# A change to a kernel

A Trainium2 kernel in Tile for eight cores. Each change is traced through the code before it is run; then its result is given, and at the end why.

## The inputs

From the reference program:

~~~python
kernel_name = 'mk_hybrid_d1_jaxref_r4_1b2991'
~~~

The reference program's inputs, by name, type and shape, before any split over the cores:

~~~text
L0_attn_a_x: bfloat16 [2, 1024, 1024]
L0_attn_a_w_attn: bfloat16 [3072, 1024]
L0_attn_a_w_proj: bfloat16 [1024, 1024]
L0_attn_a_adapter_wte: bfloat16 [10, 1024]
L0_attn_a_gating: bfloat16 [1]
L0_attn_b_Wqk_w: bfloat16 [256, 1024]
L0_attn_b_Wqk_b: bfloat16 [256]
L0_attn_b_Wv_w: bfloat16 [128, 1024]
L0_attn_b_Wv_b: bfloat16 [128]
L0_attn_b_Wo_w: bfloat16 [1024, 128]
L0_attn_b_Wo_b: bfloat16 [1024]
L0_ffn_W_base: bfloat16 [1024, 1024]
L0_ffn_b_base: bfloat16 [1024]
L0_ffn_W_router: bfloat16 [8, 1024]
L0_ffn_b_router: bfloat16 [8]
L0_ffn_lora_A: bfloat16 [8, 1024, 16]
L0_ffn_lora_B: bfloat16 [8, 16, 1024]
~~~

## The kernel

This version passes the check below.

~~~python
import numpy as np
from concourse import bass, mybir
from concourse.kernels.custom_comms.operand import DstId, remote_transfer
from concourse.libnrt import (
    PhysicalAddress,
    get_dma_mask_from_physical,
    logical_to_physical_core_id,
)
F32, BF, F16 = mybir.dt.float32, mybir.dt.bfloat16, mybir.dt.float16
AF = mybir.ActivationFunctionType
ALU = mybir.AluOpType
AX = mybir.AxisListType.X
POOL = mybir.EngineType.Pool
ARMS = 256
THRESH = 115200.0
ALL = [list(range(8))]
def input_shard_spec():
    return {"L0_attn_a_x": ("core_a", None, None)}
def _phys(arm, rank):
    lg = arm.logical % 128
    return logical_to_physical_core_id(
        lg - lg % 8 + rank, arm.node_id_4 & 1, trn_type="TRN2"
    )
def _mask(src, dst, taken, want):
    free = get_dma_mask_from_physical(src, dst) & ~taken
    mine = [e for e in range(16) if free >> e & 1][:want]
    assert len(mine) == want, (src, dst, hex(free))
    return sum(1 << e for e in mine)
def _send(dst_phys, engines, sem, src, dst):
    pa = PhysicalAddress.from_phys(dst_phys)
    return remote_transfer(
        dst_ids=[DstId(rid=pa.rid, pnc=pa.pnc)],
        dma_engine_mask=engines,
        remote_sem=sem,
        src=src,
        dst=dst,
    )
def _consts():
    ident = np.eye(128, dtype=np.float32)
    rot = np.zeros((128, 128), np.float32)
    for m in range(128):
        if m % 32 < 16:
            rot[m + 16, m] = -1.0
        else:
            rot[m - 16, m] = 1.0
    theta = 1.0 / 10000.0 ** (np.arange(0, 32, 2, dtype=np.float32) / 32)
    ang = np.arange(1024, dtype=np.float32)[None, :] * theta[np.arange(128) % 16][:, None]
    blk = (np.arange(128)[:, None] // 32 == np.arange(128)[None, :] // 32)
    onesrow = np.zeros((128, 128), np.float32)
    onesrow[::32] = 1.0
    c16 = np.concatenate([ident, rot, blk.astype(np.float32), onesrow, np.cos(ang), np.sin(ang)], 1)
    inv = np.tile(1.0 / np.arange(1, 9, dtype=np.float32), (128, 1))
    c32 = np.concatenate([ident, np.ones((128, 128), np.float32), inv], 1)
    return c16.astype(np.float16), c32.astype(np.float32)
def kernel(tc, ins, outs):
    nc = tc.nc
    I = {k.replace("L0_", ""): v for k, v in ins.items()}
    out = outs[0]
    c16n, c32n = _consts()
    c16d = nc.inline_tensor(c16n, name="c16")
    c32d = nc.inline_tensor(c32n, name="c32")
    mm = nc.tensor.matmul
    V, S, G, P = nc.vector, nc.scalar, nc.gpsimd, nc.tensor
    pid = nc.partition_id()
    grp = pid % 4
    x = I["attn_a_x"]
    from contextlib import ExitStack
    with ExitStack() as es:
        sb = es.enter_context(tc.sbuf_pool(name="sb", bufs=1))
        psum = {}
        def open_psum(name, nx=8):
            psum["nx"] = nx
            if "es" in psum:
                psum["es"].close()
            psum["es"] = ExitStack()
            psum["pool"] = psum["es"].enter_context(tc.psum_pool(name=name, bufs=1, reuse_waits="tile"))
        open_psum("psa")
        es.callback(lambda: psum["es"].close())
        es1 = ExitStack()
        s1 = es1.enter_context(tc.sbuf_pool(name="s1", bufs=1))
        wk = es1.enter_context(tc.sbuf_pool(name="wk1", bufs=2))
        def T(shape, dt, name):
            return sb.tile(shape, dt, name=name)
        def T1(shape, dt, name):
            return s1.tile(shape, dt, name=name)
        def W(shape, dt, tag, bufs=2):
            return wk.tile(shape, dt, name=tag, tag=tag, bufs=bufs)
        def PA(shape=(128, 512), dt=F32):
            return psum["pool"].tile(list(shape), dt, name="A", tag="A", bufs=2)
        def PB(shape=(128, 512), dt=F32):
            return psum["pool"].tile(list(shape), dt, name="B", tag="B", bufs=2)
        def PX(shape=(128, 512), dt=F32):
            return psum["pool"].tile(list(shape), dt, name="X", tag="X", bufs=psum["nx"])
        def PS():
            return psum["pool"].tile([128, 1024], F32, name="S", tag="S", bufs=2)
        c16 = T([128, 512], F16, "c16s")
        cs16 = T1([128, 2048], F16, "cs16")
        c32 = T([128, c32n.shape[1]], F32, "c32s")
        ident, rot = c16[:, 0:128], c16[:, 128:256]
        blk, onesr16 = c16[:, 256:384], c16[:, 384:512]
        cos, sin = cs16[:, 0:1024], cs16[:, 1024:2048]
        ident32, ones32, invk = c32[:, 0:128], c32[:, 128:256], c32[:, 256:264]
        hTa = T1([128, 8, 1024], F16, "hTa")
        waT = T1([128, 8, 768], BF, "waT")
        wan = s1.tile([128, 3, 2, 1024], BF, name="wan", tag="wan")
        xnn = [sb.tile([128, 4, 1024], BF, name=f"xn{h}", tag=f"xn{h}") for h in range(2)]
        xn = [xnn[t // 4][:, t % 4, :] for t in range(8)]
        wa = I["attn_a_w_attn"].rearrange("(s r) c -> s r c", s=3)
        xt_src = x[0]
        SY = nc.sync
        def load_x(t):
            SY.dma_start(out=xn[t], in_=xt_src[t * 128:(t + 1) * 128, :])
        def load_w(s):
            SY.dma_start(out=wan[:, s], in_=wa[s, bass.ds(grp * 256, 256), :].rearrange("(t p) c -> p t c", p=128))
        SY.dma_start(out=c16[:], in_=c16d[:, 0:512])
        load_x(0)
        load_x(1)
        load_x(2)
        load_w(1)
        load_x(3)
        load_w(0)
        SY.dma_start(out=cs16[:], in_=c16d[:, 512:2560])
        load_w(2)
        for t in range(4, 8):
            load_x(t)
        S.preload_act_table_set("natural_log_exp_and_others")
        wte = T1([10, 1024], BF, "wte")
        wr = T([8, 1024], BF, "wr")
        nc.sync.dma_start(out=wte[:], in_=I["attn_a_adapter_wte"][:, :])
        nc.sync.dma_start(out=wr[:], in_=I["ffn_W_router"][:, :])
        gat = T([128, 1], BF, "gat")
        nc.sync.dma_start(out=c32[:], in_=c32d[:, :])
        nc.sync.dma_start(out=gat[:], in_=I["attn_a_gating"][:].rearrange("(o n) -> o n", o=1).to_broadcast([128, 1]))
        wpT = sb.tile([128, 8, 1024], BF, name="wpT", tag="wpf")
        sb0 = sb
        wbT = T([128, 8, 1024], BF, "wbT")
        wqkr = T([128, 8, 256], BF, "wqkr")
        wvr = T([128, 8, 128], BF, "wvr")
        nc.sync.dma_start_transpose(out=wqkr[:], in_=I["attn_b_Wqk_w"][:, :])
        nc.sync.dma_start_transpose(out=wvr[:], in_=I["attn_b_Wv_w"][:, :])
        woN = T([128, 8, 128], BF, "woN")
        nc.sync.dma_start(out=woN[:], in_=I["attn_b_Wo_w"].rearrange("(t p) c -> p t c", p=128))
        bqk = T([1, 256], BF, "bqk")
        nc.sync.dma_start(out=bqk[:], in_=I["attn_b_Wqk_b"].rearrange("(o n) -> o n", o=1))
        bv = T([1, 128], BF, "bv")
        nc.sync.dma_start(out=bv[:], in_=I["attn_b_Wv_b"].rearrange("(o n) -> o n", o=1))
        nc.sync.dma_start_transpose(out=wpT[:], in_=I["attn_a_w_proj"][:, :])
        nc.sync.dma_start_transpose(out=wbT[:], in_=I["ffn_W_base"][:, :])
        xo = T([128, 2, 1024], BF, "xo")
        nc.sync.dma_start(
            out=xo[:], in_=x[0, bass.ds(grp * 256, 256), :].rearrange("(t p) c -> p t c", p=128)
        )
        lA = T([128, 8, 8, 16], BF, "lA")
        for c in range(8):
            nc.sync.dma_start(
                out=lA[:, c], in_=I["ffn_lora_A"][:, c * 128:(c + 1) * 128, :].rearrange("e p r -> p e r")
            )
        lB = T([128, 1024], BF, "lB")
        nc.sync.dma_start(out=lB[:], in_=I["ffn_lora_B"].rearrange("e r o -> (e r) o"))
        bb = T([128, 1024], BF, "bb")
        nc.sync.dma_start(out=bb[:], in_=I["ffn_b_base"].rearrange("(o n) -> o n", o=1).to_broadcast([128, 1024]))
        wob = T([128, 1024], BF, "wob")
        nc.sync.dma_start(out=wob[:], in_=I["attn_b_Wo_b"].rearrange("(o n) -> o n", o=1).to_broadcast([128, 1024]))
        brt = T([128, 8], BF, "brt")
        nc.sync.dma_start(out=brt[:], in_=I["ffn_b_router"].rearrange("(o n) -> o n", o=1).to_broadcast([128, 8]))
        identb = T([128, 128], BF, "identb")
        V.tensor_copy(identb[:], ident)
        blkf = T([128, 128], F32, "blkf")
        V.tensor_copy(blkf[:], blk)
        den_m = T([128, 1], F32, "den_m")
        V.tensor_reduce(den_m[:], ident.rearrange("p (j n) -> p j n", n=32)[:, :, 16], AX, ALU.add)
        id256 = T([128, 128], BF, "id256")
        V.tensor_scalar(id256[:], ident, 1.0 / 256.0, None, ALU.mult)
        onesrow = T([128, 128], BF, "onesrow")
        V.tensor_copy(onesrow[:], onesr16)
        oneb = T([128, 128], BF, "oneb")
        V.memset(oneb[:], 1.0)
        blk4 = T1([128, 32], BF, "blk4")
        V.tensor_copy(blk4[:], blk[:, 0:128:4])
        one1 = T([1, 256], BF, "one1")
        V.memset(one1[:], 1.0)
        eps = T([128, 1], F32, "eps")
        V.memset(eps[:], 1e-5)
        def rsqrt_eps(dst, var):
            S.activation(dst, var, AF.Ln, bias=eps[:])
            S.activation(dst, dst, AF.Exp, scale=-0.5)
        def bn(src, dst):
            st = W([128, 2, 6], F32, "bnst", 4)
            V.bn_stats(st[:, 0, :], src[:, 0:512])
            V.bn_stats(st[:, 1, :], src[:, 512:1024])
            V.bn_aggr(dst, st[:].rearrange("p a b -> p (a b)"))
        hhs, rss, mvs = {}, {}, {}
        def xstat(*ts):
            sts = []
            for n, t in enumerate(ts):
                st = W([128, 2, 6], F32, "bnst", 4)
                sts.append(st)
                mvs[t] = W([128, 2], F32, "mv1", 4)
                V.bn_stats(st[:, 0, :], xn[t][:, 0:512])
                if n:
                    xrstd(ts[n - 1], sts[n - 1])
                V.bn_stats(st[:, 1, :], xn[t][:, 512:1024])
            return lambda: xrstd(ts[-1], sts[-1])
        def xrstd(t, st):
            V.bn_aggr(mvs[t][:], st[:].rearrange("p a b -> p (a b)"))
            rss[t] = W([128, 1], F32, "rs1", 4)
            rsqrt_eps(rss[t][:], mvs[t][:, 1:2])
        def xnorm(t):
            hhs[t] = W([128, 1024], F16, "hh", 2)
            V.tensor_scalar(hhs[t][:], xn[t], mvs[t][:, 0:1], rss[t][:], ALU.subtract, ALU.mult)
        def xtr(t, evac, alloc):
            p = alloc((128, 1024), F16)
            for c in range(8):
                P.transpose(p[:, c * 128:(c + 1) * 128], hhs[t][:, c * 128:(c + 1) * 128], ident)
            evac(hTa[:, :, t * 128:(t + 1) * 128], p[:].rearrange("p (c n) -> p c n", c=8))
        def wtile(s, t, evac):
            p = (PA if s == 2 else PB)((128, 1024), BF)
            for c in range(8):
                P.transpose(p[:, c * 128:(c + 1) * 128], wan[:, s, t, c * 128:(c + 1) * 128], identb[:])
            col = s * 256 + t * 128
            evac(waT[:, :, col:col + 128], p[:].rearrange("p (c n) -> p c n", c=8))
        qT = T1([128, 2, 1024], F16, "qT")
        kT = T1([128, 2, 1024], F16, "kT")
        vv = T1([128, 8, 256], F16, "vv")
        qkp, qkb = {}, {}
        def qk_mm(h, which, i, half):
            col = which * 256 + i * 128
            cs = slice(512 * h, 512 * h + 512)
            key = (h, which, i)
            if half == 0:
                qkp[key] = PB()
            p = qkp[key]
            for c in range(4 * half, 4 * half + 4):
                mm(p[:], waT[:, c, col:col + 128], hTa[:, c, cs], start=(c == 0), stop=(c == 7))
            if half == 1:
                qkb[key] = W([128, 512], F16, "qb")
                (S.copy, V.tensor_copy)[h](qkb[key][:], p[:])
        def qk_rot(h, which, i):
            cs = slice(512 * h, 512 * h + 512)
            p, qb = qkp[h, which, i], qkb[h, which, i]
            mm(p[:], rot, qb[:], start=True, stop=True)
            t1 = W([128, 512], F16, "t1")
            V.tensor_tensor(t1[:], qb[:], cos[:, cs], ALU.mult)
            t2 = W([128, 512], F16, "t2")
            V.tensor_tensor(t2[:], p[:], sin[:, cs], ALU.mult)
            dst = (qT, kT)[which]
            V.tensor_tensor(dst[:, i, cs], t1[:], t2[:], ALU.add)
        def vproj(t):
            p = PB()
            ts = slice(t * 128, t * 128 + 128)
            for c in range(8):
                mm(p[:, 0:256], hTa[:, c, ts], waT[:, c, 512:768], start=(c == 0), stop=(c == 7))
            V.tensor_copy(vv[:, t, :], p[:, 0:256])
        wteT = T1([128, 8, 128], BF, "wteT")
        pas2 = [T1([128, 32, 32], F16, f"pa{h}") for h in range(2)]
        for z in (wteT, *pas2):
            G.memset(z[:], 0.0)
        EN = mybir.EngineType
        es.enter_context(tc.manual_schedule(engines={EN.PE, EN.Activation, EN.DVE, EN.Pool}))
        e1 = xstat(0, 1)
        xnorm(0)
        e1()
        e2 = xstat(2)
        xnorm(1)
        e2()
        xtr(0, S.copy, PA)
        xtr(1, S.copy, PA)
        wtile(1, 0, S.copy)
        e3 = xstat(3)
        xnorm(2)
        e3()
        wtile(1, 1, V.tensor_copy)
        xtr(2, S.copy, PA)
        xnorm(3)
        wtile(0, 0, V.tensor_copy)
        xtr(3, S.copy, PA)
        wtile(0, 1, V.tensor_copy)
        for half in range(2):
            qk_mm(0, 1, 0, half)
        for half in range(2):
            qk_mm(0, 0, 0, half)
        wtile(2, 0, V.tensor_copy)
        qk_rot(0, 1, 0)
        wtile(2, 1, S.copy)
        qk_rot(0, 0, 0)
        vproj(0)
        vproj(1)
        wrT = T([128, 8, 8], BF, "wrT")
        akb = T([128, 2, 128], F16, "akb")
        avb = T([128, 2, 128], F16, "avb")
        def adapter_kv():
            p = PB((128, 1024), BF)
            for c in range(8):
                P.transpose(p[:, c * 16:c * 16 + 10], wte[:, c * 128:(c + 1) * 128], identb[0:10, 0:10])
                P.transpose(p[:, 256 + c * 8:256 + c * 8 + 8], wr[:, c * 128:(c + 1) * 128], identb[0:8, 0:8])
            pv = p[:, 0:128].rearrange("p (c n) -> p c n", c=8)
            for j in range(4):
                V.tensor_copy(wteT[:, :, 32 * j:32 * j + 10], pv[:, :, 0:10])
            V.tensor_copy(wrT[:], p[:, 256:320].rearrange("p (c n) -> p c n", c=8))
        def adapter_k():
            for i in range(2):
                p = PB()
                for c in range(8):
                    mm(p[:, 0:128], waT[:, c, 256 + i * 128:384 + i * 128], wteT[:, c, :], start=(c == 0), stop=(c == 7))
                V.tensor_tensor(akb[:, i, :], p[:, 0:128], blk, ALU.mult)
        def adapter_v():
            p = PB()
            for c in range(8):
                mm(p[:, 0:256], wteT[:, c, :], waT[:, c, 512:768], start=(c == 0), stop=(c == 7))
            for i in range(2):
                V.tensor_tensor(avb[:, i, :], p[:, i * 128:(i + 1) * 128], blk, ALU.mult)
        ya = T1([128, 2, 1024], F16, "ya")
        ad = {}
        def adapter1(h):
            pa = pas2[h]
            sa = PB()
            for u in range(4):
                q0 = (4 * h + u) * 128
                for i in range(2):
                    mm(sa[:, (u * 2 + i) * 40:(u * 2 + i + 1) * 40], qT[:, i, q0:q0 + 128],
                       akb[:, i, :].rearrange("p (j n) -> p j n", n=32)[:, :, 0:10], start=True, stop=True)
            sv = sa[:, 0:320].rearrange("p (g n) -> p g n", n=10)
            mx = W([128, 32], F32, "amx", 1)
            V.tensor_reduce(mx[:], sv, AX, ALU.max)
            sx = W([128, 32, 10], F32, "asx", 1)
            V.tensor_tensor(sx[:], sv, mx[:].rearrange("p (g o) -> p g o", o=1).to_broadcast([128, 32, 10]), ALU.subtract)
            ex = W([128, 32, 10], F32, "aex", 2)
            S.activation(ex[:], sx[:], AF.Exp, scale=1.0 / 32.0)
            ad[h] = pa, ex
        def adapter2(h):
            pa, ex = ad[h]
            sm = W([128, 32], F32, "asm", 1)
            V.tensor_reduce(sm[:], ex[:], AX, ALU.add)
            rc = W([128, 32], F32, "arc", 1)
            V.reciprocal(rc[:], sm[:])
            rg = W([128, 32], F32, "arg", 1)
            V.tensor_scalar(rg[:], rc[:], gat[:, 0:1], None, ALU.mult)
            V.tensor_tensor(pa[:, :, 0:10], ex[:], rg[:].rearrange("p (g o) -> p g o", o=1).to_broadcast([128, 32, 10]), ALU.mult)
        def adapter3(h):
            pa, ex = ad[h]
            pat = PB((128, 1024), F16)
            for u in range(4):
                for i in range(2):
                    g0 = (u * 2 + i) * 4
                    P.transpose(pat[:, i * 512 + u * 128:i * 512 + (u + 1) * 128],
                                pa[:, g0:g0 + 4, :].rearrange("p g n -> p (g n)"), ident)
            pas = W([128, 1024], F16, "pas", 1)
            V.tensor_copy(pas[:], pat[:])
            ad[h] = pas
        def adapter4(h):
            pas = ad[h]
            for i in range(2):
                p = PB()
                mm(p[:], avb[:, i, :], pas[:, i * 512:(i + 1) * 512], start=True, stop=True)
                V.tensor_copy(ya[:, i, h * 512:(h + 1) * 512], p[:])
        yT = T([128, 4, 2, 256], F16, "yT")
        yA = T([128, 8, 256], F16, "yA")
        kvA = T([128, 4, 1024], F16, "kvA")
        def slow_tiles():
            slow = s1.tile([128, 6144], BF, name="slow", tag="wan")
            mwide, mrow = slow[:, 0:1920], slow[:, 3072:5120].rearrange("p (i q) -> p i q", i=2)
            mt = slow[:, 2048:3072].rearrange("p (t n) -> p t n", t=8)
            G.memset(mwide, 0.0)
            G.affine_select(
                mwide, mwide, pattern=[[-1, 1920]], compare_op=ALU.is_ge, fill=-1e30,
                base=896, channel_multiplier=1,
            )
            G.memset(mt, 0.0)
            return mwide, mt, T1([128, 16, 4], F32, "mxa"), mrow
        def max_pass(i, mwide, mt, mxa, mrow):
            for qt in range(8):
                L = (qt + 1) * 128
                for j in range(4):
                    r = slice(32 * j, 32 * j + 32)
                    s = PS()
                    for k0 in range(0, L, 512):
                        n = min(512, L - k0)
                        mm(s[:, k0:k0 + n], qT[r, i, qt * 128:qt * 128 + 128], kT[r, i, k0:k0 + n],
                           start=True, stop=True)
                    dm = W([128, 1024], BF, "dm", 2)
                    V.tensor_tensor_reduce(
                        dm[:, 0:L], s[:, 0:L], mwide[:, 896 - 128 * qt:896 - 128 * qt + L], 1.0, -1e30,
                        ALU.add, ALU.max, mxa[:, i * 8 + qt, j:j + 1],
                    )
            V.tensor_scalar(mt.rearrange("p t (j n) -> p t j n", n=32)[:, :, :, 0], mxa[:, i * 8:i * 8 + 8, :],
                            -1.0, None, ALU.mult)
            pt = PA((128, 1024), BF)
            for qt in range(8):
                P.transpose(pt[:, qt * 128:qt * 128 + 128], mt[:, qt, :], identb[:])
            V.tensor_copy(mrow[:, i, :], pt[:])
        def attn(i, Q, mrow):
            yp, dp = PA(), PA()
            nkb = 4 * Q + 4
            for kb in range(nkb):
                q0 = max(512 * Q, 128 * kb)
                w = 512 * (Q + 1) - q0
                o = q0 - 512 * Q
                ks = slice(kb * 128, kb * 128 + 128)
                pts = []
                for jj in range(2):
                    s = PS()
                    for j2 in range(2):
                        j = 2 * jj + j2
                        r = slice(32 * j, 32 * j + 32)
                        mm(s[:, j2 * 512:j2 * 512 + w], kT[r, i, ks], qT[r, i, q0:q0 + w], start=True, stop=False)
                        mm(s[:, j2 * 512:j2 * 512 + w], onesrow[r, :], mrow[r, i, q0:q0 + w], start=False, stop=True)
                    pt = W([128, 2, 512], BF, "pt", 7)
                    S.activation(pt[:, :, 0:w], s[:].rearrange("p (j q) -> p j q", j=2)[:, :, 0:w], AF.Exp,
                                 scale=float(32 ** -0.5))
                    if q0 == 128 * kb:
                        G.affine_select(pt[:, :, 0:128], pt[:, :, 0:128], pattern=[[0, 2], [1, 128]],
                                        compare_op=ALU.is_ge, fill=0.0, base=0, channel_multiplier=-1)
                    pts.append(pt)
                for lhs_ones, acc in ((False, yp), (True, dp)):
                    for j in range(4):
                        r = slice(32 * j, 32 * j + 32)
                        l = oneb[:, 0:32] if lhs_ones else vv[:, kb, i * 128 + 32 * j:i * 128 + 32 * j + 32]
                        mm(acc[r, o:512], l, pts[j // 2][:, j % 2, 0:w], start=(kb == 0), stop=(kb == nkb - 1))
            rc = W([128, 512], F32, "rc", 1)
            V.reciprocal(rc[:], dp[:])
            yn = W([128, 512], F32, "ys", 1)
            V.tensor_tensor(yn[:], yp[:], rc[:], ALU.mult)
            cs = slice(512 * Q, 512 * Q + 512)
            G.tensor_tensor(yT[:, 2 * Q:2 * Q + 2, i, :], yn[:].rearrange("p (d q) -> p d q", d=2),
                            ya[:, i, cs].rearrange("p (d q) -> p d q", d=2), ALU.add)
        def attn_fast(i, Q, fill, prev=None):
            nkb = 4 * Q + 4
            acc = []
            todo = []
            def av(kb, pts, o, w):
                for n in range(2):
                    for j in range(4):
                        vc = i * 128 + 32 * j
                        l = oneb[:, 0:32] if n else vv[:, kb, vc:vc + 32]
                        mm(acc[n][32 * j:32 * j + 32, o:512], l, pts[j // 2][:, j % 2, 0:w],
                           start=(kb == 0), stop=(kb == nkb - 1))
            for kb in range(nkb):
                q0 = max(512 * Q, 128 * kb)
                w = 512 * (Q + 1) - q0
                pts = []
                for jj in range(2):
                    s = PS()
                    for j2 in range(2):
                        r = slice(64 * jj + 32 * j2, 64 * jj + 32 * j2 + 32)
                        mm(s[:, j2 * 512:j2 * 512 + w], kT[r, i, kb * 128:kb * 128 + 128], qT[r, i, q0:q0 + w],
                           start=True, stop=True)
                    pt = W([128, 2, 512], BF, "pt", 7)
                    S.activation(pt[:, :, 0:w], s[:].rearrange("p (j q) -> p j q", j=2)[:, :, 0:w], AF.Exp,
                                 scale=float(32 ** -0.5))
                    if q0 == 128 * kb:
                        G.affine_select(pt[:, :, 0:128], pt[:, :, 0:128], pattern=[[0, 2], [1, 128]],
                                        compare_op=ALU.is_ge, fill=0.0, base=0, channel_multiplier=-1)
                    pts.append(pt)
                fill()
                fill()
                if kb == 0:
                    if prev:
                        prev()
                    acc += [PA(), PA()]
                    yp, dp = acc
                todo.append((kb, pts, q0 - 512 * Q, w))
                if len(todo) > 2:
                    av(*todo.pop(0))
            while todo:
                av(*todo.pop(0))
            yv = yT[:, 2 * Q:2 * Q + 2, i, :]
            def add_adapter(d=None):
                if d is None:
                    V.tensor_tensor(yv, yv, ya[:, i, 512 * Q:512 * Q + 512].rearrange("p (d q) -> p d q", d=2), ALU.add)
                else:
                    q0 = 512 * Q + 256 * d
                    V.tensor_tensor(yv[:, d], yv[:, d], ya[:, i, q0:q0 + 256], ALU.add)
            def unit_end(final=False):
                rc = W([128, 512], F32, "rc", 1)
                for d in range(2) if final else (None,):
                    qs = slice(0, 512) if d is None else slice(256 * d, 256 * d + 256)
                    S.activation(rc[:, qs], dp[:, qs], AF.Ln)
                    S.activation(rc[:, qs], rc[:, qs], AF.Exp, scale=-1.0)
                    if final:
                        V.tensor_tensor(yv[:, d], yp[:, qs], rc[:, qs], ALU.mult)
                        add_adapter(d)
                    else:
                        V.tensor_tensor(yv, yp[:].rearrange("p (d q) -> p d q", d=2), rc[:].rearrange("p (d q) -> p d q", d=2), ALU.mult)
            return unit_end, add_adapter
        woP = s1.tile([128, 8, 256], BF, name="woP", tag="wan")
        wqk2 = sb.tile([128, 2, 8, 8, 32], BF, name="wqk2", tag="xn0")
        wvo = sb.tile([128, 4096], BF, name="wvo", tag="xn1")
        wq2, wk2 = wqk2[:, 0], wqk2[:, 1]
        wv2 = wvo[:, 0:2048].rearrange("p (c h e) -> p c h e", c=8, h=8)
        woT = wvo[:, 2048:4096].rearrange("p (i o) -> p i o", i=2)
        bias2 = T([1, 3, 8, 32], BF, "bias2")
        def prep_wo():
            G.memset(woP[:], 0.0)
            G.tensor_copy(woP[:].rearrange("p t (h e) -> p t h e", e=32)[:, :, :, 0:16],
                          woN[:].rearrange("p t (h e) -> p t h e", e=16))
        def prep_woT(i):
            p = PB((128, 1024), BF)
            for t in range(8):
                P.transpose(p[:, t * 128:(t + 1) * 128], woP[:, t, i * 128:(i + 1) * 128], identb[:])
            V.tensor_copy(woT[:, i, :], p[:])
        def prep_qk(n):
            raw = wqkr[:].rearrange("p c (h e two) -> p (c h) e two", e=16, two=2)
            w2 = (wq2, wk2)[n]
            G.memset(w2, 0.0)
            G.tensor_copy(w2.rearrange("p c h e -> p (c h) e")[:, :, 0:16], raw[:, :, :, n])
        def prep_v():
            G.memset(wvo[:, 0:2048], 0.0)
            G.tensor_copy(wv2.rearrange("p c h e -> p (c h) e")[:, :, 0:16],
                          wvr[:].rearrange("p c (h e) -> p (c h) e", e=16))
        def prep_b():
            G.memset(bias2[:], 0.0)
            for n in range(2):
                G.tensor_copy(bias2[0:1, n, :, 0:16], bqk[0:1, :].rearrange("p (h e two) -> p h e two", e=16, two=2)[:, :, :, n])
            G.memset(bias2[0:1, 1:3, :, 16:17], -256.0)
            G.memset(bias2[0:1, 2, :, 16:17], 1.0)
            G.tensor_copy(bias2[0:1, 2, :, 0:16], bv[0:1, :].rearrange("p (h e) -> p h e", e=16))
        nmx = W([128, 2], F32, "nmx", 1)
        okf = T1([1, 1], mybir.dt.int32, "okf")
        sqs = {}
        def norm_sq(h):
            cs = slice(512 * h, 512 * h + 512)
            for n, m in enumerate((qT, kT)):
                sqs[h, n] = W([128, 2, 512], BF, "sq", 2)
                V.tensor_tensor(sqs[h, n][:], m[:, :, cs], m[:, :, cs], ALU.mult)
        def norm_max(h):
            p = PB()
            for n in range(4):
                mm(p[32 * n:32 * n + 32, :], blk4[:], sqs[h, n // 2][:, n % 2, :], start=True, stop=True)
            V.tensor_reduce(nmx[:, h:h + 1], p[:], AX, ALU.max)
        nm1 = W([128, 1], F32, "nm1", 1)
        def bound1():
            V.tensor_tensor(nm1[:], nmx[:, 0:1], nmx[:, 1:2], ALU.max)
        def bound2():
            p = PB()
            mm(p[0:1, 0:128], nm1[:], ident32, start=True, stop=True)
            nr = W([1, 128], F32, "nr", 1)
            V.tensor_copy(nr[:], p[0:1, 0:128])
            npr = W([1, 64], F32, "npr", 1)
            V.tensor_tensor(npr[:], nr[:, 0:64], nr[:, 64:128], ALU.mult)
            nx = W([1, 1], F32, "nx", 1)
            V.tensor_reduce(nx[:], npr[:], AX, ALU.max)
            V.tensor_scalar(okf[:], nx[:], THRESH, None, ALU.is_le)
        L = lambda f, *a: (lambda: f(*a))
        work = []
        def fill():
            if work:
                work.pop(0)()
        def drain():
            while work:
                work.pop(0)()
        evac4 = (V.tensor_copy, PB)
        def seq(*fs):
            return lambda: [f() for f in fs]
        def qkm(*a):
            return seq(L(qk_mm, *a, 0), L(qk_mm, *a, 1))
        def xst(t):
            xstat(t)()
        adds = []
        def unit(i, Q, prev):
            end, add = attn_fast(i, Q, fill, prev)
            adds.append(add)
            drain()
            return end
        work += [seq(L(vproj, 2), L(xst, 4)), seq(L(vproj, 3), L(xnorm, 4)), seq(qkm(0, 1, 1), L(xst, 5)),
                 seq(L(xtr, 4, *evac4), L(xnorm, 5)), seq(qkm(0, 0, 1), L(xst, 6)),
                 seq(L(qk_rot, 0, 1, 1), L(xtr, 5, *evac4)), L(xnorm, 6), seq(L(qk_rot, 0, 0, 1), L(xst, 7))]
        end = unit(0, 0, None)
        work += [seq(L(xtr, 6, *evac4), L(xnorm, 7)), L(vproj, 4), seq(L(vproj, 5), L(xtr, 7, *evac4)), L(vproj, 6), qkm(1, 0, 0),
                 qkm(1, 1, 0), seq(L(qk_rot, 1, 0, 0), L(vproj, 7)), L(qk_rot, 1, 1, 0)]
        end = unit(1, 0, end)
        nop = lambda: None
        work += [L(prep_wo), qkm(1, 0, 1), L(prep_qk, 1), qkm(1, 1, 1), seq(L(qk_rot, 1, 0, 1), L(prep_qk, 0)), L(qk_rot, 1, 1, 1),
                 L(adapter_kv), L(norm_sq, 0), L(adapter_k), L(adapter_v), L(norm_max, 0), L(adapter1, 0), nop, L(adapter2, 0), nop, L(adapter3, 0)]
        end = unit(0, 1, end)
        ec = ExitStack()
        cc = ec.enter_context(tc.collective(replica_groups=ALL, shared_outs=[yA[:], kvA[:]], sems=2, alternate_barrier_sems=True))
        work += [L(prep_b), seq(L(adapter4, 0), L(norm_sq, 1)), L(prep_v), L(adapter1, 1), seq(L(norm_max, 1), L(bound1)), adds[0],
                 L(adapter2, 1), L(bound2), adds[1], L(adapter3, 1), L(prep_woT, 0), L(adapter4, 1), L(prep_woT, 1), adds[2]]
        end = unit(1, 1, end)
        end(True)
        ok = nc.values_load(okf[:], min_val=0, max_val=1)
        with tc.If(ok == 0):
            st = slow_tiles()
            for i in range(2):
                max_pass(i, *st)
                for Q in range(2):
                    attn(i, Q, st[3])
        for arm in tc.SwitchCoreId([POOL], n=ARMS):
            me = arm.logical % 8
            g, ch = me % 4, me - me % 4
            src = _phys(arm, me)
            taken, tr = 0, []
            for d in range(4):
                dst = _phys(arm, ch + d)
                m = _mask(src, dst, taken, 4)
                taken |= m
                tr.append(_send(dst, m, cc.sems[0].sem, yT[:, d], yA[:, 2 * g:2 * g + 2, :]))
            cc.remote_dma_fused(tr)
        cc.wait_inc(cc.sems[0], 16, acquire=[yA[:]])
        es1.close()
        sb = es.enter_context(tc.sbuf_pool(name="s2", bufs=1, reuse_waits="tile"))
        wk = es.enter_context(tc.sbuf_pool(name="wk2", bufs=2, reuse_waits="tile"))
        def half(o):
            return slice(512 * o, 512 * o + 512)
        class Ln:
            def __init__(self, x, t):
                self.x, self.t = x[:, t, :], t
                self.st = W([128, 2, 6], F32, "bnst", 4)
            def stat(self, o):
                V.bn_stats(self.st[:, o, :], self.x[:, half(o)])
            def rstd(self):
                self.rstd1()
                self.rstd2()
            def rstd1(self):
                self.m2 = W([128, 2], F32, "m2", 2)
                self.rs = W([128, 1], F32, "rs", 2)
                self.nmr = W([128, 1], F32, "nmr", 2)
                V.bn_aggr(self.m2[:], self.st[:].rearrange("p a b -> p (a b)"))
                rsqrt_eps(self.rs[:], self.m2[:, 1:2])
            def rstd2(self):
                V.scalar_tensor_tensor(self.nmr[:], self.m2[:, 0:1], -1.0, self.rs[:], ALU.mult, ALU.mult)
            def norm(self, nv=640):
                self.h = W([128, 1024], F16, "h", 2)
                V.tensor_scalar(self.h[:, 0:nv], self.x[:, 0:nv], self.m2[:, 0:1], self.rs[:], ALU.subtract, ALU.mult)
                if nv < 1024:
                    S.activation(self.h[:, 640:1024], self.x[:, 640:1024], AF.Identity, bias=self.nmr[:], scale=self.rs[:])
            def tr(self, hT, second=S.copy):
                ts = slice(self.t * 128, self.t * 128 + 128)
                for o, cp in ((0, V.tensor_copy), (1, second)):
                    p = PX((128, 512), F16)
                    for c in range(4):
                        cc_ = slice((4 * o + c) * 128, (4 * o + c + 1) * 128)
                        P.transpose(p[:, c * 128:(c + 1) * 128], self.h[:, cc_], ident)
                    cp(hT[:, 4 * o:4 * o + 4, ts], p[:].rearrange("p (c n) -> p c n", c=4))
        class Ffn:
            def __init__(self, mmx, resid, xmid, xout):
                self.mmx, self.resid, self.xmid, self.xout = mmx, resid, xmid, xout
                self.hT = W([128, 8, 256], F16, "hT", 2)
                self.ln = [Ln(xmid, t) for t in range(2)]
                self.px, self.m, self.wx, self.hw, self.pb, self.xb = {}, {}, {}, {}, {}, {}
            def x(self, t, o):
                self.px[t, o] = PX()
                self.mmx(t, o, self.px[t, o][:])
            def xev(self, t, o, bias=True):
                V.tensor_tensor(self.xmid[:, t, half(o)], self.px[t, o][:], self.resid(t, o), ALU.add)
                if o == 1 and bias:
                    self.addb(t)
            def addb(self, t):
                if True:
                    self.xb[t] = W([128, 1024], F32, "xb", 2)
                    G.tensor_tensor(self.xb[t][:], self.xmid[:, t, :], bb[:], ALU.add)
            def proj(self, t):
                ts = slice(t * 128, t * 128 + 128)
                self.m[t] = m = PX()
                for c in range(8):
                    mm(m[:, 0:8], self.hT[:, c, ts], wrT[:, c, :], start=(c == 0), stop=(c == 7))
                for c in range(8):
                    mm(m[:, 128:256], lA[:, c].rearrange("p e r -> p (e r)"), self.hT[:, c, ts], start=(c == 0), stop=(c == 7))
            def router_steps(self, t):
                z = W([128, 8], F32, "z", 2)
                V.tensor_tensor(z[:], self.m[t][:, 0:8], brt[:], ALU.add)
                yield
                zs = W([128, 8], F32, "zs", 2)
                V.max(zs[:], z[:])
                yield
                cu = W([128, 8], F32, "cu", 2)
                V.tensor_tensor_scan(cu[:], ones32[:, 0:8], zs[:], 0.0, ALU.mult, ALU.add)
                yield
                tk = W([128, 8], F32, "tk", 2)
                V.scalar_tensor_tensor(tk[:], cu[:], -1.0, invk, ALU.add, ALU.mult)
                yield
                nt = W([128, 1], F32, "nt", 2)
                V.tensor_reduce(nt[:], tk[:], AX, ALU.max, negate=True)
                yield
                self.wx[t] = wx = W([128, 8, 16], F16, "wx", 2)
                V.tensor_scalar(wx[:], z[:].rearrange("p (e o) -> p e o", o=1).to_broadcast([128, 8, 16]), nt[:], 0.0,
                                ALU.add, ALU.max)
                yield
            def router(self, t):
                list(self.router_steps(t))
            def lora(self, t):
                m = self.m[t]
                mm(m[:, 256:384], self.wx[t][:].rearrange("p e r -> p (e r)"), ident, start=True, stop=True)
                wxT = W([128, 128], F32, "wxT", 2)
                S.copy(wxT[:], m[:, 256:384])
                self.hw[t] = W([128, 128], F16, "hw", 2)
                V.tensor_tensor(self.hw[t][:], m[:, 128:256], wxT[:], ALU.mult)
            def base(self, t, o, alloc=PX, cr=(0, 8)):
                if cr[0] == 0:
                    self.pb[t, o] = alloc()[:, 0:512]
                ts = slice(t * 128, t * 128 + 128)
                for c in range(*cr):
                    mm(self.pb[t, o], self.hT[:, c, ts], wbT[:, c, half(o)], start=(c == 0), stop=False)
            def out(self, t, o):
                mm(self.pb[t, o], self.hw[t][:], lB[:, half(o)], start=False, stop=True)
                V.tensor_tensor(self.xout(t, o), self.pb[t, o], self.xb[t][:, half(o)], ALU.add)
            def front_x(self):
                f, l0 = self, self.ln[0]
                f.x(0, 0)
                f.xev(0, 0)
                f.x(0, 1)
                l0.stat(0)
                f.xev(0, 1)
                l0.stat(1)
            def front_y(self, early=False):
                f, (l0, l1) = self, self.ln
                f.x(1, 0)
                f.xev(1, 0)
                if not early:
                    l0.rstd()
                f.x(1, 1)
                if not early:
                    l0.norm()
                l1.stat(0)
                if not early:
                    l0.tr(f.hT)
                f.xev(1, 1)
                l1.stat(1)
                f.proj(0)
                l1.rstd()
                f.base(0, 0)
                l1.norm()
                f.router(0)
                l1.tr(f.hT)
                f.lora(0)
                f.base(0, 1)
                f.out(0, 0)
        x1 = sb.tile([128, 2, 1024], F32, name="x1", tag="x13")
        x2 = T([128, 2, 1024], F32, "x2")
        def proj_a(t, o, p):
            for c in range(8):
                mm(p, yA[:, c, t * 128:(t + 1) * 128], wpT[:, c, half(o)], start=(c == 0), stop=(c == 7))
        open_psum("psd")
        f = Ffn(proj_a, lambda t, o: xo[:, t, half(o)], x1, lambda t, o: x2[:, t, half(o)])
        f.front_x()
        f.front_y()
        n2 = [Ln(x2, t) for t in range(2)]
        x2b = [W([128, 1024], F32, "xb", 2) for _ in range(2)]
        hT = W([128, 8, 256], F16, "hT", 2)
        q2 = T([128, 2, 256], F16, "q2")
        q2m = T([128, 2, 256], F16, "q2m")
        kv = T([128, 1024], F16, "kv")
        pkv = {}
        def qk2(n, w2, t0, nt, dst):
            if n not in pkv:
                pkv[n] = PX()
            p = pkv[n][:].rearrange("p (i q) -> p i q", i=2)
            ts = slice(t0 * 128, (t0 + nt) * 128)
            for i in range(2):
                for c in range(8):
                    mm(p[:, i, ts], w2[:, c, 4 * i:4 * i + 4, :].rearrange("p h e -> p (h e)"), hT[:, c, ts], start=(c == 0), stop=False)
                mm(p[:, i, ts], bias2[0:1, n, 4 * i:4 * i + 4, :].rearrange("p h e -> p (h e)"), one1[0:1, 0:128 * nt],
                   start=False, stop=True)
            S.copy(dst.rearrange("p (i q) -> p i q", i=2)[:, :, ts], p[:, :, ts])
        def v2(t):
            if 2 not in pkv:
                pkv[2] = PX()
            p = pkv[2][:, t * 256:(t + 1) * 256]
            for c in range(8):
                mm(p, hT[:, c, t * 128:(t + 1) * 128], wv2[:, c].rearrange("p h e -> p (h e)"), start=(c == 0), stop=False)
            mm(p, one1[0:1, 0:128], bias2[0:1, 2].rearrange("p h e -> p (h e)"), start=False, stop=True)
            V.tensor_copy(kv[:, 512 + t * 256:512 + (t + 1) * 256], p)
        def add_wob(t):
            G.tensor_tensor(x2b[t][:], x2[:, t, :], wob[:], ALU.add)
        n2[0].stat(0)
        f.proj(1)
        f.out(0, 1)
        f.router(1)
        n2[0].stat(1)
        f.base(1, 0)
        n2[0].rstd()
        n2[0].norm()
        f.lora(1)
        n2[0].tr(hT)
        f.out(1, 0)
        n2[1].stat(0)
        f.base(1, 1)
        f.out(1, 1)
        n2[1].stat(1)
        n2[1].rstd()
        qk2(1, wk2, 0, 1, kv[:, 0:512])
        v2(0)
        n2[1].norm()
        n2[1].tr(hT)
        qk2(1, wk2, 1, 1, kv[:, 0:512])
        v2(1)
        for arm in tc.SwitchCoreId([POOL], n=ARMS):
            me = arm.logical % 8
            g, ch = me % 4, me - me % 4
            src = _phys(arm, me)
            taken, tr = 0, []
            for d in range(4):
                dst = _phys(arm, ch + d)
                m = _mask(src, dst, taken, 4)
                taken |= m
                tr.append(_send(dst, m, cc.sems[1].sem, kv[:, :], kvA[:, (g - d) % 4, :]))
            cc.remote_dma_fused(tr)
        for t in range(2):
            add_wob(t)
        for i in range(2):
            p = PX()
            for c in range(8):
                mm(p[:, 0:256], wq2[:, c, 4 * i:4 * i + 4, :].rearrange("p h e -> p (h e)"), hT[:, c, :], start=(c == 0), stop=False)
            mm(p[:, 0:256], bias2[0:1, 0, 4 * i:4 * i + 4, :].rearrange("p h e -> p (h e)"), one1[:], start=False, stop=True)
            S.copy(q2[:, i, :], p[:, 0:256])
        open_psum("psb", 3)
        mxb = T([128, 4, 4, 3], F32, "mxb")
        mtb = T([128, 4, 128], BF, "mtb")
        V.memset(mtb[:], 0.0)
        y2 = T([128, 2, 256], F16, "y2")
        kk4 = kvA[:].rearrange("p k (i n) -> p k i n", n=256)
        order = [(0, 0), (1, 0), (0, 1), (1, 1)]
        mps = {}
        def mpm(g, n):
            i, t = order[g]
            mps[g, n] = ps2 = [PX(), PX()]
            w = 512 if n < 2 else 256
            for u in range(2):
                j = 2 * (n % 2) + u
                r = slice(32 * j, 32 * j + 32)
                mm(ps2[u][:, 0:w], q2[r, i, t * 128:t * 128 + 128], kk4[r, 1:3, i, :] if n < 2 else kk4[r, 3, i, :],
                   start=True, stop=True)
        def mpr(g, n, *us):
            w = 512 if n < 2 else 256
            for u in us or (0, 1):
                V.tensor_reduce(mxb[:, g, 2 * (n % 2) + u, n // 2:n // 2 + 1], mps[g, n][u][:, 0:w], AX, ALU.max)
        def mpair(g, n):
            mpm(g, n)
            mpr(g, n)
        ows = {}
        def own(i, jj, red=True):
            ows[i, jj] = ps2 = [PX(), PX()]
            for t in range(2):
                for u in range(2):
                    r = slice(64 * jj + 32 * u, 64 * jj + 32 * u + 32)
                    mm(ps2[u][:, t * 256:t * 256 + 256], q2[r, i, t * 128:t * 128 + 128], kv[r, i * 256:i * 256 + 256],
                       start=True, stop=True)
            if red:
                ownr(i, jj, 0, 1)
        def ownr(i, jj, *us):
            for u in us:
                V.tensor_reduce(mxb[:, i:4:2, 2 * jj + u, 2], ows[i, jj][u][:].rearrange("p (t n) -> p t n", t=2), AX, ALU.max)
        own(0, 0)
        own(0, 1)
        own(1, 0)
        cc.wait_inc(cc.sems[1], 16, acquire=[kvA[:]])
        ec.close()
        fin = [sb0.tile([128, 8, 512], BF, name="fin0", tag="wpf"), T([128, 8, 512], BF, "fin1"),
               T([128, 8, 512], BF, "fin2"), sb0.tile([128, 8, 512], BF, name="fin3", tag="xn0")]
        ov = out.rearrange("b (g t p) c -> t p (b g) c", g=4, p=128)
        cc = es.enter_context(tc.collective(replica_groups=ALL, shared_outs=[q[:] for q in fin], sems=4, alternate_barrier_sems=True))
        x3 = sb.tile([128, 2, 1024], F32, name="x3", tag="x13")
        x4 = [T([128, 512], BF, f"x4{n}") for n in range(4)]
        def mfin1(g):
            V.tensor_reduce(mtb[:, g, :].rearrange("p (j n) -> p j n", n=32)[:, :, 16], mxb[:, g], AX, ALU.max)
        mf = {}
        def mfm(g):
            mf[g] = PX()
            mm(mf[g][:, 0:128], mtb[:, g, :], id256[:], start=True, stop=True)
        def mfa(g):
            i, t = order[g]
            ts = slice(t * 128, t * 128 + 128)
            V.tensor_tensor(q2m[:, i, ts], mf[g][:, 0:128], q2[:, i, ts], ALU.add)
        accs, epts, rcs = {}, {}, {}
        def es_(g, hf, jj):
            i, t = order[g]
            s = PS()
            for b4 in range(4):
                kk, tt = 2 * hf + b4 // 2, b4 % 2
                for j2 in range(2):
                    r = slice(64 * jj + 32 * j2, 64 * jj + 32 * j2 + 32)
                    c0 = j2 * 512 + b4 * 128
                    mm(s[:, c0:c0 + 128], kvA[r, kk, i * 256 + tt * 128:i * 256 + tt * 128 + 128], q2m[r, i, t * 128:t * 128 + 128],
                       start=True, stop=True)
            pt = W([128, 2, 512], BF, "pt", 6)
            S.activation(pt[:].rearrange("p a b -> p (a b)"), s[:], AF.Exp)
            epts[g, hf, jj] = pt
        def eav(g, hf):
            i, t = order[g]
            if hf == 0:
                accs[g] = psum["pool"].tile([128, 256], F32, name="acc", tag="acc", bufs=1)
            a = accs[g]
            for n in range(2 if g == 3 else 1):
                for b4 in range(4):
                    kk, tt = 2 * hf + b4 // 2, b4 % 2
                    for j in range(4):
                        vo = 512 + tt * 256 + i * 128 + 32 * j
                        l = oneb[:, 0:32] if n else kvA[:, kk, vo:vo + 32]
                        mm(a[32 * j:32 * j + 32, 128 * n:128 * n + 128], l, epts[g, hf, j // 2][:, j % 2, b4 * 128:b4 * 128 + 128],
                           start=(hf == 0 and b4 == 0 and n == 0), stop=(hf == 1 and b4 == 3 and (n == 1 or g < 3)))
        dns = {}
        def edn(g):
            dns[g] = W([128, 128], F32, "dn", 2)
            S.activation(dns[g][:], accs[g][:, 0:128], AF.Copy, scale=den_m[:, 0:1])
        def efin1(g):
            p = PX()
            mm(p[:, 0:128], blkf[:], dns[g][:], start=True, stop=True)
            rc = W([128, 128], F32, "rc", 2)
            S.activation(rc[:], p[:, 0:128], AF.Ln)
            S.activation(rc[:], rc[:], AF.Exp, scale=-1.0)
            rcs[g] = rc
        def efin2(g):
            i, t = order[g]
            V.scalar_tensor_tensor(y2[:, i, t * 128:t * 128 + 128], accs[g][:, 0:128], float(128 ** -0.5), rcs[g][:], ALU.mult, ALU.mult)
        def proj_b(t, o, p):
            for i in range(2):
                mm(p, y2[:, i, t * 128:(t + 1) * 128], woT[:, i, half(o)], start=(i == 0), stop=(i == 1))
        def ship(n, t, cs):
            for arm in tc.SwitchCoreId([POOL], n=ARMS):
                me = arm.logical % 8
                src, dst = _phys(arm, me), _phys(arm, 0)
                if me:
                    cc.remote_dma_fused([_send(dst, get_dma_mask_from_physical(src, dst), cc.sems[n].sem, x4[n][:], fin[n][:, me, :])])
                else:
                    if n == 0:
                        cc.wait_entry_barrier(synchronizes=[fin[0][:]])
                    cnt = sum(bin(get_dma_mask_from_physical(_phys(arm, r), dst)).count("1") for r in range(1, 8))
                    cc.wait_inc(cc.sems[n], cnt, acquire=[fin[n][:]])
            with tc.If(pid == 0):
                nc.sync.dma_start(out=ov[t][:, 0, cs], in_=x4[n][:])
                for a, b in ((1, 4), (4, 8)):
                    nc.sync.dma_start(out=ov[t][:, a:b, cs], in_=fin[n][:, a:b, :])
        f = Ffn(proj_b, lambda t, o: x2b[t][:, half(o)], x3, lambda t, o: x4[2 * t + o][:])
        l0, l1 = f.ln
        for n in range(4):
            mpair(0, n)
        own(1, 1, False)
        mfin1(0)
        ownr(1, 1, 0)
        mfm(0)
        mfa(0)
        ownr(1, 1, 1)
        es_(0, 0, 0)
        mpair(1, 0)
        es_(0, 0, 1)
        mpair(1, 1)
        mpm(1, 2)
        es_(0, 1, 0)
        mpr(1, 2)
        mpair(1, 3)
        mfin1(1)
        es_(0, 1, 1)
        mpm(2, 0)
        mpr(2, 0, 0)
        eav(0, 0)
        mfm(1)
        mfa(1)
        mpr(2, 0, 1)
        es_(1, 0, 0)
        for g in (1, 2):
            mpair(g + 1, 1)
            eav(g - 1, 1)
            edn(g - 1)
            es_(g, 0, 1)
            mpair(g + 1, 2)
            mpair(g + 1, 3)
            mfin1(g + 1)
            efin1(g - 1)
            es_(g, 1, 0)
            if g == 1:
                mpm(3, 0)
                mpr(3, 0, 0)
            es_(g, 1, 1)
            mfm(g + 1)
            efin2(g - 1)
            mfa(g + 1)
            if g == 1:
                mpr(3, 0, 1)
            eav(g, 0)
            es_(g + 1, 0, 0)
        eav(2, 1)
        edn(2)
        es_(3, 0, 1)
        f.x(0, 0)
        f.xev(0, 0)
        efin1(2)
        efin2(2)
        es_(3, 1, 0)
        f.x(0, 1)
        l0.stat(0)
        es_(3, 1, 1)
        f.xev(0, 1)
        l0.stat(1)
        eav(3, 0)
        l0.rstd1()
        l0.norm(1024)
        eav(3, 1)
        rc = W([128, 128], F32, "rc", 2)
        S.activation(rc[:], accs[3][:, 128:256], AF.Ln)
        S.activation(rc[:], rc[:], AF.Exp, scale=-1.0)
        rcs[3] = rc
        l0.tr(f.hT)
        efin2(3)
        f.x(1, 0)
        f.x(1, 1)
        f.proj(0)
        r = f.router_steps(0)
        f.xev(1, 0)
        l1.stat(0)
        f.xev(1, 1, False)
        next(r)
        l1.stat(1)
        next(r)
        l1.rstd1()
        next(r)
        next(r)
        next(r)
        next(r)
        f.base(0, 0, PS)
        f.lora(0)
        l1.rstd2()
        l1.norm()
        f.out(0, 0)
        ship(0, 0, half(0))
        f.addb(1)
        l1.tr(f.hT)
        f.proj(1)
        f.base(0, 1, PS)
        f.router(1)
        f.out(0, 1)
        ship(1, 0, half(1))
        f.lora(1)
        open_psum("psg")
        f.base(1, 0)
        f.out(1, 0)
        ship(2, 1, half(0))
        f.base(1, 1)
        f.out(1, 1)
        ship(3, 1, half(1))
~~~

## The check

Each version is built for the chip and then run in the instruction-level simulator with its race detector on. The run must end, and the outputs must be finite and agree with the reference within bounds. A version can fail by a data race, a semaphore race, a deadlock, NaN or inf, wrong values, a read of memory that it has not written, or a refusal by the build. The simulator fills memory that was never written with NaN and refuses most reads of bytes that still belong to an earlier tile. Tile gives a tile its slot at its first write; tiles of one tag take their slots in the order in which the code first writes them, while other ready work may be reordered; a deadlock over slots is found when the kernel is built.

## Change 1, to the kernel above

~~~diff
--- before.py
+++ after.py
@@ -427,13 +427,12 @@
             nkb = 4 * Q + 4
             acc = []
             todo = []
-            def av(kb, pts, o, w):
-                for n in range(2):
-                    for j in range(4):
-                        vc = i * 128 + 32 * j
-                        l = oneb[:, 0:32] if n else vv[:, kb, vc:vc + 32]
-                        mm(acc[n][32 * j:32 * j + 32, o:512], l, pts[j // 2][:, j % 2, 0:w],
-                           start=(kb == 0), stop=(kb == nkb - 1))
+            def av(n, kb, pts, o, w):
+                for j in range(4):
+                    vc = i * 128 + 32 * j
+                    l = oneb[:, 0:32] if n else vv[:, kb, vc:vc + 32]
+                    mm(acc[n][32 * j:32 * j + 32, o:512], l, pts[j // 2][:, j % 2, 0:w],
+                       start=(kb == 0), stop=(kb == nkb - 1))
             for kb in range(nkb):
                 q0 = max(512 * Q, 128 * kb)
                 w = 512 * (Q + 1) - q0
@@ -451,18 +450,20 @@
                         G.affine_select(pt[:, :, 0:128], pt[:, :, 0:128], pattern=[[0, 2], [1, 128]],
                                         compare_op=ALU.is_ge, fill=0.0, base=0, channel_multiplier=-1)
                     pts.append(pt)
-                fill()
-                fill()
+                    if len(todo) > 1:
+                        av(jj, *todo[0])
+                    fill()
+                if len(todo) > 1:
+                    todo.pop(0)
                 if kb == 0:
                     if prev:
                         prev()
                     acc += [PA(), PA()]
                     yp, dp = acc
                 todo.append((kb, pts, q0 - 512 * Q, w))
-                if len(todo) > 2:
-                    av(*todo.pop(0))
             while todo:
-                av(*todo.pop(0))
+                av(0, *todo[0])
+                av(1, *todo.pop(0))
             yv = yT[:, 2 * Q:2 * Q + 2, i, :]
             def add_adapter(d=None):
                 if d is None:
@@ -561,21 +562,21 @@
             adds.append(add)
             drain()
             return end
-        work += [seq(L(vproj, 2), L(xst, 4)), seq(L(vproj, 3), L(xnorm, 4)), seq(qkm(0, 1, 1), L(xst, 5)),
-                 seq(L(xtr, 4, *evac4), L(xnorm, 5)), seq(qkm(0, 0, 1), L(xst, 6)),
-                 seq(L(qk_rot, 0, 1, 1), L(xtr, 5, *evac4)), L(xnorm, 6), seq(L(qk_rot, 0, 0, 1), L(xst, 7))]
+        work += [seq(L(vproj, 2), L(xst, 4)), seq(L(vproj, 3), L(xnorm, 4)), seq(L(qk_mm, 0, 1, 1, 0), L(xst, 5)), L(qk_mm, 0, 1, 1, 1),
+                 seq(L(xtr, 4, *evac4), L(xnorm, 5)), seq(L(qk_rot, 0, 1, 1), L(xst, 6)), L(qk_mm, 0, 0, 1, 0), L(qk_mm, 0, 0, 1, 1),
+                 seq(L(xtr, 5, *evac4), L(xnorm, 6)), seq(L(qk_rot, 0, 0, 1), L(xst, 7))]
         end = unit(0, 0, None)
-        work += [seq(L(xtr, 6, *evac4), L(xnorm, 7)), L(vproj, 4), seq(L(vproj, 5), L(xtr, 7, *evac4)), L(vproj, 6), qkm(1, 0, 0),
-                 qkm(1, 1, 0), seq(L(qk_rot, 1, 0, 0), L(vproj, 7)), L(qk_rot, 1, 1, 0)]
+        work += [seq(L(xtr, 6, *evac4), L(xnorm, 7)), L(vproj, 4), L(xtr, 7, *evac4), L(vproj, 5), L(qk_mm, 1, 0, 0, 0),
+                 L(qk_mm, 1, 0, 0, 1), L(vproj, 6), L(qk_rot, 1, 0, 0)]
         end = unit(1, 0, end)
-        nop = lambda: None
-        work += [L(prep_wo), qkm(1, 0, 1), L(prep_qk, 1), qkm(1, 1, 1), seq(L(qk_rot, 1, 0, 1), L(prep_qk, 0)), L(qk_rot, 1, 1, 1),
-                 L(adapter_kv), L(norm_sq, 0), L(adapter_k), L(adapter_v), L(norm_max, 0), L(adapter1, 0), nop, L(adapter2, 0), nop, L(adapter3, 0)]
+        work += [L(prep_wo), L(qk_mm, 1, 1, 0, 0), L(qk_mm, 1, 1, 0, 1), L(vproj, 7), L(qk_rot, 1, 1, 0), seq(L(qk_mm, 1, 0, 1, 0), L(prep_qk, 1)),
+                 L(qk_mm, 1, 0, 1, 1), L(adapter_kv), L(qk_rot, 1, 0, 1), L(norm_sq, 0), L(qk_mm, 1, 1, 1, 0), seq(L(qk_mm, 1, 1, 1, 1), L(prep_qk, 0)),
+                 L(adapter_k), L(qk_rot, 1, 1, 1), L(norm_max, 0), L(adapter_v)]
         end = unit(0, 1, end)
         ec = ExitStack()
         cc = ec.enter_context(tc.collective(replica_groups=ALL, shared_outs=[yA[:], kvA[:]], sems=2, alternate_barrier_sems=True))
-        work += [L(prep_b), seq(L(adapter4, 0), L(norm_sq, 1)), L(prep_v), L(adapter1, 1), seq(L(norm_max, 1), L(bound1)), adds[0],
-                 L(adapter2, 1), L(bound2), adds[1], L(adapter3, 1), L(prep_woT, 0), L(adapter4, 1), L(prep_woT, 1), adds[2]]
+        work += [L(prep_b), L(adapter1, 0), L(norm_sq, 1), L(prep_v), L(adapter2, 0), L(adapter1, 1), L(norm_max, 1), L(adapter2, 1), L(adapter3, 0),
+                 L(bound1), L(adapter3, 1), L(bound2), seq(L(adapter4, 0), adds[0]), L(prep_woT, 0), seq(L(adapter4, 1), adds[1]), seq(L(prep_woT, 1), adds[2])]
         end = unit(1, 1, end)
         end(True)
         ok = nc.values_load(okf[:], min_val=0, max_val=1)
~~~

### Trace

1. The hunks, in the diff's order:
 - `av` takes `n` as an argument. One call writes only `acc[0]` (yp) or `acc[1]` (dp), both of tag A.
 - The kb loop issues `av(jj, *todo[0])` and one `fill()` after each jj. The pop moves ahead of the append, and the tail loop calls both halves. This touches tags A, S and `pt` (7 bufs).
 - The lists for units (0,0) and (1,0) split `qk_mm` into halves. They touch tag B (2 banks), `qb`, `hh`, `mv1`, `rs1` and `vv`.
 - The list for (0,1) takes in `vproj(7)` and `qk_rot(1,1,0)`. The adapter1(0) to adapter3(0) items leave it.
 - The list for (1,1) receives all adapter stages of both halves, and `adds` are attached to later items. It touches `aex` (2), `pas` (1), B, `ya` and `yT`.

2. `av` order. At kb=0 and kb=1, `todo` holds 0 and 1 entries, so nothing is issued. At kb=2 it holds kb 0 and 1: jj=0 runs yp for kb 0, jj=1 runs dp for kb 0, then the pop. At kb=3 the same happens for kb 1. The tail runs kb 2 and 3. `acc` was filled at kb=0, before any use. Each accumulator still sees kb ascending, with start at kb 0 and stop at nkb-1. Live `pt` tiles are 2×2 waiting plus 2 current, 6 against 7. This closes.

3. Unit (0,0): 10 items, 8 fills and 2 drained after the loop. `vproj(2)` and `vproj(3)` run at kb=0, and the first `av` on `vv[:, 2]` is in the tail. Tag B: `qk_mm(0,1,1)` holds one bank while `xtr(4)` uses the other, then the rot ends the first. `qk_mm(0,0,1)`, `xtr(5)` and the rot repeat that. `hh` is at most two live: `xnorm(5)` follows `xtr(4)` and `xnorm(6)` follows `xtr(5)`. `mvs[t]` is written by `xst` ahead of each `xnorm(t)`. The drain ends with `qk_rot(0,0,1)`, so unit (1,0) finds q and k of i=1, h=0 written.

4. Unit (1,0): 8 items in 8 fills. `xtr(6)` and `xtr(7)` precede `qk_mm(1,0,0,0)`, which reads hTa columns 512 to 1023. `vproj(5)` reads t=5, transposed in the earlier unit. `qk_rot(1,0,0)` is last, so unit (0,1) finds qT i=0 columns 512 to 1023 at its kb=0.

5. Unit (0,1): 16 items in 16 fills. Does kb=4 read kT columns 512 and up before they exist? Eight fills have run by then, and `qk_rot(1,1,0)` is item 4 counting from 0. `vproj(7)` is item 3, and `av` for kb 7 is in the tail. Both close.

6. Tag B around `adapter_k` (item 12): the `qk_mm(1,1,1)` tile stays live until the rot at item 13, while `adapter_k` takes two B tiles in turn. Can the second get a bank? The first is freed by its `V.tensor_tensor(akb...)`, which needs nothing later, so the same bank is reused beside the live one. The passing list needs the same freedom: `qkm(0,1,1)`, `xtr(4)`, `qkm(0,0,1)`, then the rot of the first. A free bank is enough, not a fixed rotation. `adapter_kv` (item 7) writes wteT before items 12 and 15 read it.

7. Other orders: `norm_sq(0)` is item 9 and `norm_max(0)` item 14. `norm_sq(1)` comes in the next unit, so `sq` with 2 bufs is free by then. `wqk2` overwrites xn0 long after the last reader of x tiles 0 to 3, and wvo is written after `xnorm(7)`.

8. Unit (1,1), items from 0: prep_b, adapter1(0), norm_sq(1), prep_v, adapter2(0), adapter1(1), norm_max(1), adapter2(1), adapter3(0), bound1, adapter3(1), bound2, adapter4(0)+adds[0], prep_woT(0), adapter4(1)+adds[1], prep_woT(1)+adds[2]. `aex` has at most two live tiles. `amx` and `asx` end inside their stage. `akb` and `avb` are written in the unit before.

9. `pas` is `W([128, 1024], F16, "pas", 1)`, one slot. Item 8 writes the h=0 tile by `V.tensor_copy(pas[:], pat[:])`. Its readers are the two matmuls `mm(p[:], avb[:, i, :], pas[:, i * 512:(i + 1) * 512], ...)` of `adapter4(0)`, item 12. Item 10, `adapter3(1)`, writes a second `pas` tile. Is the slot free then? No: its release depends on item 12. In the old order `adapter4(0)` preceded `adapter3(1)`, so one slot sufficed.

10. Could the matmuls of item 12 still run ahead of the stalled copy? `tc.manual_schedule` names PE, Activation, DVE and Pool, so those streams keep the written order. PE goes on past the transposes of item 10, whose `pat` holds one B bank until the stalled DVE copy reads it. Item 11 puts its matmul into the other B bank (nm1 comes from item 9, ahead of the stall). That bank is released only by `V.tensor_copy(nr[:], p[0:1, 0:128])`, behind the stalled copy on DVE.

11. Item 12 then calls `PB()` for its first matmul. Both banks are held: `pat` of h=1 and the tile of bound2. So PE waits for DVE to free a B bank, while DVE waits for PE to read the h=0 `pas`. Even with a bank for i=0, the i=1 matmul, also a reader of `pas`, would need one more, and the evacuation into `ya` sits behind the stalled copy. The cycle is closed on every schedule keeping the written order.

12. The remaining places: `adds[0]` reads ya i=0 columns 0 to 511 after `adapter4(0)`, and adds[1] the i=1 half. adds[2] and the final `add_adapter` read columns 512 and up, after `adapter4(1)`. yv of unit (0,1) is written by `prev` at kb=0. No data fault there.

13. Weighing: the attention reordering and the first three lists hold. The certain fault is the single `pas` slot asked for twice, with the release behind the second request on both engines. It is a slot cycle, which the build finds before any simulation. The forecast is a deadlock.

Verdict before the run: it deadlocks (chance of passing: 3 in 100).

### Result

The version deadlocked.

~~~text
concourse.bass_interp.DeadlockException: Deadlock detected!
Tile pas_1228 (needed by I-1229, InstTensorCopy from kernel.py::348) is waiting for a slot of tag 'pas' (without tag= or offset=, a tile's tag is its name) of pool 'wk1' (bufs=1); all of that tag's slots are held by pas_1196.
Tile B_1259 (needed by I-1260, InstMatmult from kernel.py::354) is waiting for a slot of tag 'B' (without tag= or offset=, a tile's tag is its name) of pool 'psa' (bufs=2); all of that tag's slots are held by B_1219, B_1240.
If the tiles on a line above must be live at the same time, raise bufs= for their tag or give some of them another tag.
Core 0, ins I-1243, InstTensorCopy from kernel.py::538 deadlocked waiting for instruction I-1229, InstTensorCopy from kernel.py::348 to start in instruction I-1243
Core 0, ins I-1245, InstTensorTensor from kernel.py::540 deadlocked waiting for instruction I-1243, InstTensorCopy from kernel.py::538 to complete in instruction I-1245
Core 0, ins I-1247, InstTensorReduce from kernel.py::542 deadlocked waiting for instruction I-1245, InstTensorTensor from kernel.py::540 to complete in instruction I-1247
Core 0, ins I-1248, InstTensorScalarPtr from kernel.py::543 deadlocked waiting for instruction I-1247, InstTensorReduce from kernel.py::542 to complete in instruction I-1248
Core 0, ins I-1261, InstTensorCopy from kernel.py::355 deadlocked waiting for instruction I-1260, InstMatmult from kernel.py::354 to complete in instruction I-1261
Core 0, ins I-1261, InstTensorCopy from kernel.py::355 deadlocked waiting for instruction I-1248, InstTensorScalarPtr from kernel.py::543 to start in instruction I-1261
Core 0, ins I-1263, InstMatmult from kernel.py::354 deadlocked waiting for instruction I-1260, InstMatmult from kernel.py::354 to start in instruction I-1263
Core 0, ins I-1264, InstTensorCopy from kernel.py::355 deadlocked waiting for instruction I-1263, InstMatmult from kernel.py::354 to complete in instruction I-1264
[cut]
~~~

## Trying a fix

Steps 9 to 11 found it: pas_1228, wanted by I-1229, waits on pas_1196, while B_1259, wanted by I-1260, waits on B_1219 (`pat`) and B_1240 (bound2). A repair can put `adapter4(0)` ahead of `adapter3(1)`; reordering needs no second `pas` slot.

~~~diff
--- before.py
+++ after.py
@@ -577,5 +577,5 @@
         cc = ec.enter_context(tc.collective(replica_groups=ALL, shared_outs=[yA[:], kvA[:]], sems=2, alternate_barrier_sems=True))
         work += [L(prep_b), L(adapter1, 0), L(norm_sq, 1), L(prep_v), L(adapter2, 0), L(adapter1, 1), L(norm_max, 1), L(adapter2, 1), L(adapter3, 0),
-                 L(bound1), L(adapter3, 1), L(bound2), seq(L(adapter4, 0), adds[0]), L(prep_woT, 0), seq(L(adapter4, 1), adds[1]), seq(L(prep_woT, 1), adds[2])]
+                 L(bound1), seq(L(adapter4, 0), adds[0]), L(bound2), L(adapter3, 1), L(prep_woT, 0), seq(L(adapter4, 1), adds[1]), seq(L(prep_woT, 1), adds[2])]
         end = unit(1, 1, end)
         end(True)
~~~

Both readers of the first `pas` tile now precede the second `pas` write, and every B tile of these items is evacuated by an instruction written before the next item. The adds still follow the `ya` writes they read, bound2 still follows bound1, and no space is added. The remaining risk is a fault in the split `av` calls or the earlier lists, which the failed build hid; the orders recounted there close, so a pass is expected. Chance of passing: 93 in 100.

The patched version passed the check.

The pass confirms that putting `adapter4(0)` ahead of `adapter3(1)` ends the slot cycle, and the patch cures the fault for the check, though the patched version was not run on a chip. It gives up only the place of two items: `adapter3(1)` no longer precedes `bound2` and `adapter4(0)`. The reordering was not the only repair open: a second `pas` slot would also remove the wait, at 2 KiB more per partition; its fit was not tested.

## Why change 1 failed

The deciding rule rests on the slot rule under "The check" and on the message: when all of its tag's slots are held, a new tile waits until a holder's last use is done, and in a `tc.manual_schedule` region a stalled copy on a listed engine holds back all that follows it there on that engine. Before the change, `adapter4(0)` stood near the head of the list for unit (1,1), ahead of `adapter3(1)`, so one `pas` slot sufficed.

On a chip. The build stops while the instructions are being ordered, so no program exists and nothing reaches a chip.

The trace in hindsight. The forecast of a deadlock was right. Step 9 decided it by finding the second `pas` request ahead of `adapter4(0)`, and steps 10 and 11 closed the cycle through the two B banks; these deciding steps hold. Step 11's remark that one more bank would still leave the i=1 matmul short follows from the code, but was not run. The pass of the patched version, which keeps the other hunks, supports steps 2 to 7 and the order of `adds` in step 12, without testing any hunk alone.

To carry over. When stages of a software pipeline are reordered under a manual schedule, check for each tag that every use of the tile whose slot a new tile needs either stands before the new tile's first write or can run without anything that this write, while it waits, holds back on its own engine.
